# A change to a kernel

A Trainium2 kernel in Tile. Each change is traced through the code before it is run; then its result is given, and at the end why.

## The inputs

From the reference program:

~~~python
kernel_name = 'mk_prb_d2_jaxref_r8_5d6802'
~~~

The reference program's inputs, by name, type and shape:

~~~text
L0_attn_x: float32 [2, 512, 256]
L0_attn_rope_cache: float32 [512, 128]
L0_attn_position_ids: int32 [1, 512]
L0_attn_W_qkvz: float32 [256, 12288]
L0_attn_W_ba: float32 [256, 64]
L0_attn_conv_w: float32 [8192, 4]
L0_attn_dt_bias: float32 [32]
L0_attn_A_log: float32 [32]
L0_attn_norm_w: float32 [128]
L0_attn_W_out: float32 [4096, 256]
L0_ffn_w_gate_up: float32 [2048, 256]
L0_ffn_w_proj: float32 [256, 1024]
L1_attn_w_q: float32 [256, 256]
L1_attn_w_k: float32 [256, 64]
L1_attn_w_v: float32 [256, 64]
L1_attn_w_o: float32 [256, 256]
L1_attn_attn_norm_w: float32 [256]
L1_attn_moe_norm_w: float32 [256]
L1_attn_gate_w: float32 [256, 8]
L1_attn_w1: float32 [8, 256, 128]
L1_attn_w3: float32 [8, 256, 128]
L1_attn_w2: float32 [8, 128, 256]
L1_ffn_w1: float32 [1024, 256]
L1_ffn_b1: float32 [1024]
L1_ffn_w2: float32 [256, 1024]
L1_ffn_b2: float32 [256]
~~~

## The kernel

This version passes the check below. Parts that the changes do not touch are left out, as marked.

~~~python
import math
from contextlib import ExitStack, contextmanager, nullcontext
import numpy as np
import concourse.bass as bass
import concourse.tile as tile
from concourse import mybir
from concourse._compat import with_exitstack
F32 = mybir.dt.float32
F32R = mybir.dt.float32r
BF16 = mybir.dt.bfloat16
AF = mybir.ActivationFunctionType
ALU = mybir.AluOpType
AX = mybir.AxisListType
PSUM = bass.MemoryType.PSUM
DRAM = bass.MemoryType.DRAM
P = 128
D = 256
KD = D // P
B = 2
T = 512
N = B * T
HK = 16
HV = 32
NC = T // P
FF0 = 1024
FF1 = 1024
NH = 16
HD = 16
NE = 8
# ... lines 30 to 32 left out
class Pool:
    def __init__(self, g, pool):
        self.g, self.pool = g, pool
    def tile(self, shape, dtype, tag, name, bufs=None):
        t = self.pool.tile(shape, dtype, tag=tag, name=name, bufs=bufs) if bufs else self.pool.tile(shape, dtype, tag=tag, name=name)
        ring = self.g.rings.setdefault((id(self.pool), tag), [bufs or self.pool.bufs, []])
        ring[1].append(t.name)
        return t
def unit(nc):
    return nc.unit() if isinstance(nc, Plan) else nullcontext()
class Op:
    def __init__(self, engine):
        self.engine, self.calls, self.cost, self.lag = engine, [], 0.0, 0.0
        self.before = {}
class Recorder:
    def __init__(self, plan, engine, real):
        self.plan, self.engine, self.real = plan, engine, real
    def __getattr__(self, name):
        return lambda *args, **kwargs: self.plan.record(self.engine, name, getattr(self.real, name), args, kwargs)
class Plan:
    def __init__(self, g):
        self.g, self.ops, self.open, self.inside, self.last = g, [], None, 0, None
        self.seen, self.users = {}, {}
        for name, engine in (("tensor", "PE"), ("vector", "DVE"), ("scalar", "ACT"), ("gpsimd", "POOL"), ("sync", "SP")):
            setattr(self, name, Recorder(self, engine, getattr(g.real, name)))
    @contextmanager
    def unit(self):
        self.inside += 1
        yield
        self.inside -= 1
        if not self.inside:
            self.open = None
    def table(self, out, in_, func, **kw):
        op = self.scalar.activation(out, in_, func, **kw)
        if self.last:
            op.before.setdefault(self.last[0], False)
        if not self.last or self.last[1] != func:
            op.cost += 1290.0
        self.last = op, func
    def record(self, engine, name, call, args, kwargs):
        if self.inside and self.open and self.open.engine == engine:
            op = self.open
        else:
            op = Op(engine)
            self.ops.append(op)
        self.open = op if self.inside else None
        aps = [x for x in (*args, *kwargs.values()) if isinstance(x, bass.AP)]
        out = kwargs["out"] if "out" in kwargs else args[0]
        outs = [out] + [kwargs[k] for k in ("accum_out",) if k in kwargs]
        ins = [x for x in aps if not any(x is o for o in outs)]
        op.calls.append((call, args, kwargs))
        cost, lag = self.price(engine, name, out, ins, args, kwargs)
        op.cost += cost
        op.lag = max(op.lag, lag)
        for x in ins:
            self.touch(op, x, False)
        for x in outs:
            self.touch(op, x, True)
        return op
    def touch(self, op, x, writes):
        p, f = (0, 1), (0, 1)
        if x.space != DRAM:
            step, parts = x.ap[0]
            p0, f0 = divmod(x.offset, step)
            p = p0, p0 + parts
            if x.space != PSUM:
                f = f0, f0 + sum((n - 1) * s for s, n in x.ap[1:]) + 1
        past, kept = self.seen.get(x.name, ()), []
        for old in past:
            o, w, p1, f1 = old
            if p1[0] < p[1] and p[0] < p1[1] and f1[0] < f[1] and f[0] < f1[1] and o is not op:
                turns = writes or w or (x.space == PSUM and o.engine != op.engine)
                if turns and not (x.space == DRAM and writes and w):
                    op.before[o] = True
                if writes and x.space != DRAM and p[0] <= p1[0] and p1[1] <= p[1] and f[0] <= f1[0] and f1[1] <= f[1]:
                    continue
            kept.append(old)
        kept.append((op, writes, p, f))
        self.seen[x.name] = kept
        self.users.setdefault(x.name, {})[op] = None
    @staticmethod
    def price(engine, name, out, ins, args, kwargs):
        n = 1
        for s in out.shape[1:]:
            n *= s
        if name == "dma_start":
            return 480.0, 1000.0 + n * out.shape[0] * 4 / 115.0
        if engine == "PE":
            if name == "transpose":
                return 109.0, 250.0
            w, x = ins[0], ins[1]
            if w.dtype == F32R:
                return max(112.0, n / 2.2) + 14, 250.0
            side = max(w.shape[-1], x.shape[0])
            if side <= 32:
                return 32.0, 250.0
            if side <= 64:
                return 134.0, 250.0
            return 2 * max(n / 1.2 + 4, 107.0) * min(1.0, 1.16 * w.shape[-1] / P), 250.0
        psum = any(x.space == PSUM for x in (out, *ins))
        if engine == "DVE":
            if name == "transpose":
                return 464.0, 150.0
            if name == "scalar_tensor_tensor":
                return 125 + 1.04 * n, 150.0
            if name != "tensor_tensor" and not psum:
                return 65 + 0.66 * n, 150.0
            return 65 + 1.04 * n, 150.0
        if engine == "ACT":
            if "accum_out" in kwargs:
                return 366.0, 170.0
            scaled = any(isinstance(kwargs.get(k), bass.AP) for k in ("scale", "bias"))
            return 110 + 0.84 * n + 36 * scaled, 170.0
        if ALU.pow in args:
            return 160.0 * n + 340, 100.0
        if name == "affine_select":
            return 605.0, 125.0
        return 125 + 2.13 * n, 125.0
    def schedule(self):
        ops = self.ops
        place = {op: n for n, op in enumerate(ops)}
        for bufs, names in self.g.rings.values():
# ... lines 155 to 159 left out
        after = {op: [] for op in ops}
# ... lines 161 to 163 left out
        def gap(o, op):
            if not op.before[o] or o.engine == op.engine == "PE":
                return 0.0
            return min(o.lag, 115.0) if o.engine == op.engine else o.lag
# ... lines 168 to 191 left out
        return order
    def issue(self):
        with self.g.tc.manual_schedule():
            for op in self.schedule():
                for call, args, kwargs in op.calls:
                    call(*args, **kwargs)
def mm_group(nc, out, pairs):
    last = len(pairs) - 1
    with unit(nc):
        for n, (lhsT, rhs) in enumerate(pairs):
            nc.tensor.matmul(out, lhsT, rhs, start=n == 0, stop=n == last)
def split(nc, hi, lo, src, hi_engine=None, lo_engine=None):
    if hi_engine is None or hi_engine is nc.scalar:
        nc.scalar.copy(hi, src)
    else:
        hi_engine.tensor_copy(hi, src)
    (lo_engine or nc.gpsimd).tensor_tensor(lo, src, hi.bitcast(F32), ALU.subtract)
def mm_split(nc, out, pairs, start=True, stop=True):
    steps = []
    for (ah, al), (bh, bl) in pairs:
        if bl is not None:
            steps.append((ah, bl))
        steps.append((ah, bh))
        if al is not None:
            steps.append((al, bh))
    last = len(steps) - 1
    with unit(nc):
        for n, (lhsT, rhs) in enumerate(steps):
            nc.tensor.matmul(out, lhsT, rhs, start=start and n == 0, stop=stop and n == last)
def rsqrt(g, y, x):
    g.nc.gpsimd.tensor_tensor(y, x, g.half.to_broadcast(list(x.shape)), ALU.pow)
def token_layernorm(g, dst, src):
    nc = g.nc
    nt = src.shape[1]
    st = g.tmp.tile([P, nt, 6], F32, tag="bnst", name="bnst")
    mv = g.tmp.tile([P, nt, 2], F32, tag="bnmv", name="bnmv")
# ... lines 228 to 230 left out
    r = g.tmp.tile([P, nt], F32, tag="bnr", name="bnr")
# ... lines 232 to 235 left out
    return mv[:, :, 1], r
def channels(g, src, outs, tag="tr", seqs=range(B)):
    nc = g.nc
    for b in seqs:
        for k in range(KD):
            ps = g.psum(tag)
            for c in range(NC):
                nc.tensor.transpose(ps[:, c * P : (c + 1) * P], src[:, b * NC + c, k * P : (k + 1) * P], g.ident)
            outs(k, slice(b * T, (b + 1) * T), ps)
def ternary_groups(g, pool, wT, src, width, kt):
    nc = g.nc
    for k in range(kt):
        for c0 in range(0, width, T):
            w = min(T, width - c0)
            c = slice(c0, c0 + w)
            def t(name):
                return pool.tile([P, T], BF16, tag=name, name=name)[:, :w]
            raw = pool.tile([P, T], F32, tag="q_raw", name="q_raw", bufs=3)[:, :w]
# ... lines 254 to 267 left out
def ffn0(g, tp, table, acc, xh, xl, w_gu, w_proj):
    nc, tc = g.nc, g.tc
    nf, w = FF0 // P, 2 * P
    block = tp.tile([P, P], F32, tag="block", name="block", bufs=1)
    nc.sync.dma_start(out=block, in_=g.block)
    g.block64 = tp.tile([P, P], BF16, tag="blk", name="blk", bufs=1)
    nc.vector.tensor_copy(g.block64, block)
    guT = tp.tile([P, KD, 2 * FF0], F32R, tag="guT", name="guT", bufs=1)
    prT = tp.tile([P, nf, D], F32R, tag="prT", name="prT", bufs=1)
    ternary_groups(g, tp, guT, lambda k, c: w_gu[k * P : (k + 1) * P, c], 2 * FF0, KD)
    ternary_groups(g, tp, prT, lambda k, c: w_proj[k * P : (k + 1) * P, c], D, nf)
    def products():
        for n in range(N // w):
            t = slice(n * w, (n + 1) * w)
            hh = tp.tile([P, nf, w], F32R, tag="f0h", name="f0h")
            hl = tp.tile([P, nf, w], F32R, tag="f0l", name="f0l")
            tot = g.psum("lv")[0:1, :w]
            for f in range(nf):
# ... lines 286 to 289 left out
                h = tp.tile([P, w], F32, tag="f0s", name="f0s")
# ... lines 291 to 293 left out
                sq = tp.tile([P, w], F32, tag="f0q", name="f0q")
                nc.scalar.activation(sq, h, AF.Square)
                nc.tensor.matmul(tot, g.ones[:, 0:1], sq, start=f == 0, stop=f == nf - 1)
            r = tp.tile([1, w], F32, tag="f0r", name="f0r")
# ... lines 298 to 301 left out
            rc = tp.tile([P, 2], F32, tag="f0c", name="f0c")
# ... lines 303 to 312 left out
def gates(g, pool, table, xh, xl, w_ba, dt_bias, a_log):
    nc, tc = g.nc, g.tc
    nt = B * NC
    def keep(name):
        return pool.tile([P, nt, HV], F32, tag=name, name=name)
    beta, ngc, neg, kd, el = keep("beta"), keep("ngc"), keep("neg"), keep("kd"), keep("el")
    rows = g.dram.tile([B, 2, HV, T], F32, tag="rows", name="rows")
    with tc.tile_pool(name="gt", bufs=1) as tp:
        def t(name):
            return tp.tile([P, nt, HV], F32, tag=name, name=name)
        wba = tp.tile([P, KD, 2 * HV], F32, tag="wba", name="wba")
        nc.sync.dma_start(out=wba, in_=w_ba.rearrange("(k p) n -> p k n", p=P))
        wh = tp.tile([P, KD, 2 * HV], F32R, tag="wbah", name="wbah")
        wl = tp.tile([P, KD, 2 * HV], F32R, tag="wbal", name="wbal")
        split(nc, wh, wl, wba, lo_engine=nc.vector)
        dtb = tp.tile([P, HV], F32, tag="dtb", name="dtb")
        nc.sync.dma_start(out=dtb, in_=dt_bias.partition_broadcast(P))
        na = tp.tile([P, HV], F32, tag="na", name="na")
# ... lines 331 to 339 left out
        upper = tp.tile([P, P], F32, tag="upper", name="upper")
        after = tp.tile([P, P], F32, tag="after", name="after")
        nc.sync.dma_start(out=upper, in_=g.upper)
        nc.sync.dma_start(out=after, in_=g.after)
        def heads(x):
            return x.rearrange("p t (g r) -> p t g r", r=2)
# ... lines 346 to 352 left out
        table(e, e, AF.Ln, bias=g.one)
# ... lines 354 to 366 left out
        for b in range(B):
            for w, src in ((0, gc), (1, eg)):
                hc = tp.tile([P, HV, NC], F32, tag="hc", name="hc", bufs=2)
# ... lines 370 to 372 left out
                hr = tp.tile([P, P], F32, tag="hr", name="hr", bufs=2)
# ... lines 374 to 376 left out
def layer0(g, acc, a):
    nc, tc = g.nc, g.tc
    w_qkvz, w_out = a["w_qkvz"], a["w_out"]
    U = 2 * NC
    with ExitStack() as st:
        def pool(name, bufs, stack=st):
            return Pool(g, stack.enter_context(tc.tile_pool(name=name, bufs=bufs)))
        hp, wp, cp, yp, up = pool("split", 1), pool("gw", 1), pool("gc", 1), pool("gy", 2), pool("gu", 1)
        last = []
        def table(out, in_, func, **kw):
            if isinstance(nc, Plan):
                nc.table(out, in_, func, **kw)
                return
            with ExitStack() as after:
                while last:
                    after.enter_context(tc.issue_after(last.pop()))
                last.append(nc.scalar.activation(out, in_, func, **kw).ins)
        ff = st.enter_context(ExitStack())
        fp = pool("ff", 2, ff)
        xh = hp.tile([P, KD, N], F32R, tag="xh", name="xh")
        xl = hp.tile([P, KD, N], F32R, tag="xl", name="xl")
        xn = fp.tile([P, B * NC, D], F32, tag="f0h", name="xn0")
# ... lines 399 to 402 left out
        beta, ngc, neg, kd, el, rows = gates(g, cp, table, xh, xl, a["w_ba"], a["dt_bias"], a["a_log"])
        conv = cp.tile([P, 64, 4], F32, tag="conv", name="conv")
        nc.sync.dma_start(out=conv, in_=a["conv_w"])
        normw = cp.tile([P, 1], F32, tag="normw", name="normw")
        nc.sync.dma_start(out=normw, in_=a["norm_w"].unsqueeze(1))
        ws = {}
        def load(name, c0, width, bufs):
            pool = wp if name == "wk" else wl
            hi = pool.tile([P, KD, width], F32R, tag=f"{name}h", name=f"{name}h", bufs=bufs)
            lo = pool.tile([P, KD, width], F32R, tag=f"{name}l", name=f"{name}l", bufs=bufs)
            for c in range(0, width, 2 * P):
                raw = wp.tile([P, KD, 2 * P], F32, tag="raw", name="raw", bufs=2)
                nc.sync.dma_start(out=raw, in_=w_qkvz[:, c0 + c : c0 + c + 2 * P].rearrange("(k p) n -> p k n", p=P))
                split(nc, hi[:, :, c : c + 2 * P], lo[:, :, c : c + 2 * P], raw)
            ws[name] = hi, lo
        def convolved(name, group, b, dst):
            s = slice(b * T + group % 4 * P, b * T + (group % 4 + 1) * P)
            hi, lo = ws[name]
            ps = g.psum("mm")
            mm_split(nc, ps, [((xh[:, k, s], xl[:, k, s]), (hi[:, k, :], lo[:, k, :])) for k in range(KD)])
            tap = conv[:, group, :]
            nc.scalar.activation(dst, ps, AF.Identity, scale=tap[:, 3:4])
            for j in (1, 2, 3):
                nc.vector.scalar_tensor_tensor(dst[:, j:], ps[:, : T - j], tap[:, 3 - j : 4 - j], dst[:, j:], op0=ALU.mult, op1=ALU.add)
# ... lines 427 to 430 left out
        def chunk_rows(src):
            ps = g.psum("tr").rearrange("p (c d) -> p c d", c=NC)
            with unit(nc):
                for c in range(NC):
                    nc.tensor.transpose(ps[:, c, :], src[:, c * P : (c + 1) * P], g.ident)
            return ps
        def squares(dst, ps):
            with unit(nc):
                for c in range(NC):
                    nc.scalar.activation(ps[:, c, :], ps[:, c, :], AF.Square, accum_out=dst[:, c : c + 1])
        def started(h):
            seqs = heads[h] = [Seq() for b in range(B)]
            for b, s in enumerate(seqs):
                s.b, s.h, s.units = b, h, []
            return seqs
        def keys_pre(h, seqs):
            for s in seqs:
                s.k = yp.tile([P, T], F32, tag="k", name="k", bufs=7)
                convolved("wk", HK + h, s.b, s.k)
        def weights(h):
            if h + 2 < HK and (h + 2) % 4 == 0:
                load("wk", (HK // 4 + (h + 2) // 4) * 6 * P, T, 1)
            if h % 4 == 0:
                load("wq", h // 4 * 6 * P, T, 1)
            if h % 2 == 0:
                load("wv", (HK // 2 + h // 2) * 6 * P, T, 1)
            load("wz", h * 6 * P + T, 2 * P, 1)
        def decays(h, seqs):
            for s in seqs:
                b = s.b
                s.units = []
                for r in range(2):
                    u = Unit()
                    u.s, u.r, u.vh = s, r, 2 * h + r
                    u.e = up.tile([P, NC, P], F32, tag="e", name="e", bufs=12)
# ... lines 466 to 470 left out
        def keys_norm(h, seqs):
            for s in seqs:
                ps = chunk_rows(s.k)
                s.rows = yp.tile([P, NC, P], F32, tag="krows", name="krows", bufs=6)
                nc.scalar.copy(s.rows, ps)
                s.ss = up.tile([P, NC], F32, tag="kss", name="kss", bufs=6)
                squares(s.ss, ps)
        def keys_decay(h, seqs):
            for s in seqs:
                b = s.b
                cols = slice(b * NC, (b + 1) * NC)
                rk = up.tile([P, NC], F32, tag="rk", name="rk", bufs=2)
                r2 = up.tile([P, NC], F32, tag="r2", name="r2", bufs=2)
                s.rinv = up.tile([P, NC], F32, tag="rinv", name="rinv", bufs=6)
# ... lines 485 to 488 left out
                s.c = up.tile([P, NC, 2], F32, tag="cc", name="cc", bufs=6)
                s.nc = up.tile([P, NC, 2], F32, tag="ncc", name="ncc", bufs=6)
                s.ckd = up.tile([P, NC, 2], F32, tag="ckd", name="ckd", bufs=6)
# ... lines 492 to 500 left out
                s.nt = up.tile([P, U, P], F32, tag="nt", name="nt", bufs=4)
# ... lines 502 to 506 left out
        def base_load(seqs):
            scr = g.dram.tile([B, U, 4, 32, 32], F32, tag="scr1", name="scr1", bufs=2)
            for s in seqs:
                for m in range(4):
                    d = slice(32 * m, 32 * m + 32)
                    nc.sync.dma_start(out=scr[s.b, :, m].rearrange("u j i -> j u i"), in_=s.nt[d, :, d])
            nb = up.tile([P, 32, 32], F32, tag="nb", name="nb", bufs=1)
            for two in range(2):
                nc.sync.dma_start(out=nb[64 * two : 64 * two + 64].rearrange("p j i -> p (j i)"), in_=scr.rearrange("b u m j i -> (b u m) (j i)"))
            return nb
        def base(nb):
            xc = up.tile([P, 16, 32], F32, tag="xc", name="xc", bufs=1)
            nc.sync.dma_start(out=xc.rearrange("p q i -> p (q i)"), in_=g.eyes)
            tmp = up.tile([P, 136], F32, tag="xtmp", name="xtmp", bufs=1)
# ... lines 521 to 526 left out
            scr = g.dram.tile([B, U, 4, 16, 2, 32], F32, tag="scr2", name="scr2", bufs=2)
# ... lines 528 to 530 left out
        def inverse(h, seqs, scr):
# ... lines 532 to 542 left out
            for s in seqs:
                xt, x, nt = s.xt, s.x, s.nt
                s.a = ul.tile([P, U, 32], F32, tag="a", name="a32", bufs=2)
# ... lines 546 to 562 left out
            for s in seqs:
                s.a = ul.tile([P, U, 64], F32, tag="a", name="a64", bufs=2)
# ... lines 565 to 574 left out
        def queries(h, s):
            ps = g.psum("mm").rearrange("p (c i) -> p c i", c=NC)
            with unit(nc):
                for c in range(NC):
                    d = slice(c * P, (c + 1) * P)
                    nc.tensor.matmul(ps[:, c, :], s.k[:, d], s.q[:, d], start=True, stop=True)
            for u in s.units:
                nc.vector.tensor_tensor(u.e, u.e, ps, ALU.mult)
        def values(u):
            ps = chunk_rows(u.v)
            u.vb = ul.tile([P, NC, P], F32, tag="vb", name="vb", bufs=6)
            nc.vector.tensor_tensor(u.vb, ps, u.s.rinv.unsqueeze(2).to_broadcast([P, NC, P]), ALU.mult)
        def started_queries(s):
            s.qg = ul.tile([P, 2, T - P], F32, tag="qg", name="qg", bufs=2)
            nc.sync.dma_start(out=s.qg, in_=rows[s.b, 1, 2 * s.h : 2 * s.h + 2, P:].unsqueeze(0).to_broadcast([P, 2, T - P]))
            nc.gpsimd.tensor_tensor(s.qg, s.qg, s.q[:, P:].unsqueeze(1).to_broadcast([P, 2, T - P]), ALU.mult)
        def scan(s, c):
            t8 = s.b * NC + c
            d = slice(c * P, (c + 1) * P)
            def t2(name, bufs):
                return ul.tile([P, 2, P], F32, tag=name, name=name, bufs=bufs)
            def ps4():
                return g.psum("sc").rearrange("p (w r i) -> p w r i", w=2, r=2)
# ... lines 598 to 629 left out
        def finish(h, seqs):
            ps = g.psum("lv")
            for s in seqs:
                nc.scalar.activation(s.q, s.q, AF.Square, scale=math.sqrt(1e-6) * P)
                for u in s.units:
                    u.sq = ul.tile([P, T], F32, tag="vb", name="zsq", bufs=6)
# ... lines 636 to 644 left out
            rows = ul.tile([P, T], F32, tag="a", name="zrow", bufs=2)
# ... lines 646 to 651 left out
            tot = ul.tile([P, B, 2, NC], F32, tag="tot", name="tot", bufs=2)
# ... lines 653 to 655 left out
        def project(h, seqs, tot):
            f = ul.tile([P, B, 2, NC], F32, tag="ftok", name="ftok", bufs=2)
            flat = [x.rearrange("p b r c -> p (b r c)") for x in (f, tot)]
            rsqrt(g, *flat)
            return f
# ... lines 661 to 674 left out
        def out_weights(h):
            w = yl.tile([P, 2, D], F32, tag="wo", name="wo", bufs=2)
            nc.sync.dma_start(out=w, in_=w_out[h])
            nc.vector.tensor_scalar(w, w, normw, None, op0=ALU.mult)
            wo[h] = w
        def keys(h, seqs):
            if not seqs[0].units:
                decays(h, seqs)
            keys_norm(h, seqs)
            keys_decay(h, seqs)
            return base_load(seqs)
# ... lines 686 to 700 left out
        for n in range(nxt):
            x = zp.tile([P, U, P], F32, tag=f"xt{n}", name=f"xt{n}")
            nc.gpsimd.memset(x, 0.0)
            xts.append(x)
        for n in range(2):
            x = zp.tile([P, U, 64], F32, tag=f"xb{n}", name=f"xb{n}")
# ... lines 707 to 711 left out
        for h in range(HK):
# ... lines 713 to 716 left out
            for s in cur:
                s.q = vp.tile([P, T], F32, tag="q", name="q", bufs=4)
                convolved("wq", h, s.b, s.q)
                for u in s.units:
                    u.v = vp.tile([P, T], F32, tag="v", name="v", bufs=4)
# ... lines 722 to 730 left out
            for s in cur:
                t = slice(s.b * T, (s.b + 1) * T)
                s.z = yl.tile([P, 2, T], F32, tag="z", name="z", bufs=4)
# ... lines 734 to 765 left out
def top2(g, pool, table, index, hm, gw):
    nc = g.nc
    nt = B * NC
    ps = g.psum("mm")[:, : nt * NE].rearrange("p (t e) -> p t e", e=NE)
# ... lines 770 to 772 left out
    def te(name):
        return pool.tile([P, nt, NE], F32, tag=name, name=name)
    def t1(name):
        return pool.tile([P, nt], F32, tag=name, name=name)
    def over(x):
        return x.unsqueeze(2).to_broadcast([P, nt, NE])
# ... lines 779 to 785 left out
    def best(name):
        v, at, one, first = t1(f"{name}v"), te(f"{name}a"), te(f"{name}o"), t1(f"{name}f")
        nc.vector.tensor_reduce(v, p, AX.X, ALU.max)
        nc.vector.tensor_tensor(at, p, over(v), ALU.is_equal)
        nc.vector.scalar_tensor_tensor(at, at, -100.0, index.unsqueeze(1).to_broadcast([P, nt, NE]), op0=ALU.mult, op1=ALU.add)
        nc.vector.tensor_reduce(first, at, AX.X, ALU.min)
        nc.vector.tensor_tensor(one, at, over(first), ALU.is_equal)
        return v, one
# ... lines 794 to 801 left out
    c = pool.tile([P, NE, nt], F32, tag="gc", name="gcw")
    nc.vector.tensor_tensor(c.rearrange("p e t -> p t e"), o1, o2, ALU.add)
    pt = g.psum("mm")[: nt * NE, :P]
    nc.tensor.transpose(pt, c.rearrange("p e t -> p (e t)"), g.ident)
    cs = pool.tile([nt * NE, P], F32, tag="gcs", name="gcs")
    nc.vector.tensor_copy(cs, pt)
    rows = g.dram.tile([NE, N], F32, tag="erows", name="erows")
    nc.sync.dma_start(out=rows.rearrange("e (t p) -> (e t) p", p=P), in_=cs)
    return rows
def layer1(g, out, acc, a):
    nc, tc = g.nc, g.tc
    nt, nf = B * NC, FF1 // P
    with ExitStack() as st:
        def pool(name, bufs=1, stack=st, **kw):
            return stack.enter_context(tc.tile_pool(name=name, bufs=bufs, **kw))
        wp, cp, sp = pool("l1w"), pool("l1"), pool("l1s", 2)
        last = []
        def table(out, in_, func, **kw):
            with tc.issue_after(last.pop()) if last else nullcontext():
                last.append(nc.scalar.activation(out, in_, func, **kw).ins)
        def const(name):
            c = wp.tile([P, CONSTS[name].shape[1]], F32, tag=name, name=name)
            nc.sync.dma_start(out=c, in_=getattr(g, name))
            return c
        def column(name, src, k):
            c = wp.tile([P, k], F32, tag=name, name=name)
            nc.sync.dma_start(out=c, in_=src.rearrange("(k p) -> p k", p=P))
            return c
        def loaded(pool, name, src, shape):
            hi = pool.tile([P, *shape], F32R, tag=f"{name}h", name=f"{name}h")
            lo = pool.tile([P, *shape], F32R, tag=f"{name}l", name=f"{name}l")
            for n in range(shape[0]):
                raw = pool.tile([P, *shape[1:]], F32, tag=f"{name}r", name=f"{name}r", bufs=2)
                nc.sync.dma_start(out=raw, in_=src(n))
                split(nc, hi[:, n], lo[:, n], raw)
            return hi, lo
        def ternary_whole(dst, src, kt, width):
            n = kt * width
            raw = wp.tile([P, kt, width], F32, tag="x2", name="tw")
            nc.sync.dma_start(out=raw, in_=src.rearrange("(k p) n -> p k n", p=P))
            f = raw.rearrange("p a b -> p (a b)")
            ab = wp.tile([P, n], BF16, tag="twa", name="twa")
            s = sp.tile([P, 1], F32, tag="tws", name="tws")
# ... lines 845 to 847 left out
            hi = sp.tile([P, 1], F32, tag="twh", name="twh")
            lo = sp.tile([P, 1], F32, tag="twl", name="twl")
# ... lines 850 to 853 left out
        f1 = wp.tile([P, KD, FF1], F32R, tag="f1", name="f1")
        f2 = wp.tile([P, nf, D], F32R, tag="f2", name="f2")
        ternary_whole(f1, a["f1"], KD, FF1)
        ternary_whole(f2, a["f2"], nf, D)
        wqkv = wp.tile([P, KD, D + 8 * HD], F32, tag="wqkv", name="wqkv")
        nc.sync.dma_start(out=wqkv, in_=a["w_qkv"].rearrange("(k p) n -> p k n", p=P))
        anw = column("anw", a["anorm_w"], KD)
        wqh = wp.tile([P, KD, D + 8 * HD], F32R, tag="wqh", name="wqh")
        wql = wp.tile([P, KD, D + 8 * HD], F32R, tag="wql", name="wql")
# ... lines 863 to 868 left out
        b2s = wp.tile([P, D], F32, tag="b2s", name="b2s")
# ... lines 870 to 873 left out
        cmask = wp.tile([P, P], BF16, tag="cmask", name="cmask")
        nc.vector.tensor_copy(cmask, below)
        identb = wp.tile([P, P], BF16, tag="identb", name="identb")
        nc.vector.tensor_copy(identb, g.ident)
        xn = cp.tile([P, nt, D], F32, tag="xn1", name="xn1")
        xh = cp.tile([P, KD, N], F32R, tag="xh1", name="xh1")
        xl = cp.tile([P, KD, N], F32R, tag="xl1", name="xl1")
        at = st.enter_context(ExitStack())
        ap = pool("l1a", 1, at)
        qs = [ap.tile([P, NH // 2, T], F32R, tag=f"qs{b}", name=f"qs{b}") for b in range(B)]
        ks = [ap.tile([P, 2, 4, T], F32R, tag=f"ks{b}", name=f"ks{b}") for b in range(B)]
        v = ap.tile([P, nt, 4, 32], F32, tag="v", name="v")
        nc.gpsimd.memset(v[:, :, :, HD : HD + 1], 1.0)
        nc.gpsimd.memset(v[:, :, :, HD + 1 :], 0.0)
        for b in range(B):
            nc.gpsimd.memset(ks[b][64:, 0].bitcast(F32), 0.0)
            nc.gpsimd.memset(ks[b][:64, 1].bitcast(F32), 0.0)
        qt = at.enter_context(ExitStack())
        qp = pool("l1q", 1, qt)
        q3s, k3s = [], []
        for n in range(2):
            q3 = qp.tile([P, NH, 64], F32R, tag=f"q3{n}", name=f"q3{n}")
            k3 = qp.tile([P, 4, 2, 64], F32R, tag=f"k3{n}", name=f"k3{n}")
            nc.gpsimd.memset(q3[:, :, 48:].bitcast(F32), 0.0)
            nc.gpsimd.memset(k3[:, :, :, 50:].bitcast(F32), 0.0)
            nc.gpsimd.memset(k3[:, :, :, 48:50].bitcast(F32), -1.0)
            q3s.append(q3)
            k3s.append(k3)
        def normed(b):
            i0 = b * NC
            i = slice(i0, i0 + NC)
            var, r0 = token_layernorm(g, xn[:, i], acc[:, i])
            channels(g, xn, lambda k, t, ps: split(nc, xh[:, k, t], xl[:, k, t], ps, lo_engine=nc.vector), "mm", [b])
            r = sp.tile([P, NC], F32, tag="rms1", name="rms1")
            nc.vector.tensor_tensor(r, r0, r0, ALU.mult)
            nc.vector.tensor_tensor(r, r, var, ALU.mult)
            nc.vector.tensor_scalar(r, r, 1e-5, None, op0=ALU.add)
            rsqrt(g, r, r)
            ar = qp.tile([P, NC, 2, 8], F32, tag="ar", name="ar", bufs=2)
            for w, x in ((0, cos), (1, sin)):
                nc.vector.tensor_tensor(ar[:, :, w, :], x, r.unsqueeze(2).to_broadcast([P, NC, 8]), ALU.mult)
            for c in range(NC):
                nc.vector.tensor_tensor(acc[:, i0 + c, :], acc[:, i0 + c, :], b2s, ALU.add)
            return r, ar
        def qkv(b, c, r, ar):
            i = b * NC + c
            t, tc_ = slice(i * P, (i + 1) * P), slice(c * P, (c + 1) * P)
            q3, k3 = q3s[i % 2], k3s[i % 2]
            ps = g.psum("mm")[:, : D + 8 * HD]
            mm_split(nc, ps, [((xh[:, k, t], xl[:, k, t]), (wqh[:, k, :], wql[:, k, :])) for k in range(KD)])
            nc.scalar.activation(v[:, i, :, :HD], ps[:, D + 4 * HD :].rearrange("p (h d) -> p h d", d=HD), AF.Identity, scale=r[:, c : c + 1])
            x = ps[:, : D + 4 * HD].rearrange("p (h i two) -> p h i two", two=2, i=8)
            nh = NH + 4
            xc = qp.tile([P, nh, 8, 2], F32, tag="xc", name="xc", bufs=2)
            xs = qp.tile([P, nh, 8, 2], F32, tag="xs", name="xs", bufs=2)
            for dst, w in ((xc, 0), (xs, 1)):
                nc.vector.tensor_tensor(dst, x, ar[:, c, w, :].unsqueeze(1).unsqueeze(3).to_broadcast([P, nh, 8, 2]), ALU.mult)
            nc.gpsimd.tensor_tensor(xc[:, :, :, 0], xc[:, :, :, 0], xs[:, :, :, 1], ALU.subtract)
            nc.gpsimd.tensor_tensor(xc[:, :, :, 1], xc[:, :, :, 1], xs[:, :, :, 0], ALU.add)
            rot = xc.rearrange("p h i two -> p h (i two)")
            qr, kr = rot[:, :NH], rot[:, NH:]
            nc.scalar.copy(q3[:, :, :HD], qr)
            nc.scalar.copy(q3[:, :, HD : 2 * HD], qr)
            nc.vector.tensor_tensor(q3[:, :, 2 * HD : 3 * HD], qr, q3[:, :, :HD].bitcast(F32), ALU.subtract)
            kr2 = kr.unsqueeze(2).to_broadcast([P, 4, 2, HD])
            nc.scalar.copy(k3[:, :, :, :HD], kr2)
            nc.scalar.copy(k3[:, :, :, 2 * HD : 3 * HD], kr2)
            nc.vector.tensor_tensor(k3[:, :, :, HD : 2 * HD], kr2, k3[:, :, :, :HD].bitcast(F32), ALU.subtract)
            for n0, src in ((0, q3), (4, q3), (None, k3)):
                pt = g.psum("tr").rearrange("p (n t) -> p n t", n=4)
                s = src.rearrange("p a b -> p (a b)") if src is q3 else src.rearrange("p a b c -> p (a b c)")
                for n in range(4):
                    m = (n0 or 0) + n
                    nc.tensor.transpose(pt[:, n, :], s[:, m * P : (m + 1) * P].bitcast(F32), g.ident)
                if n0 is None:
                    nc.scalar.copy(ks[b][:64, 0, :, tc_], pt[:64])
                    nc.vector.tensor_copy(ks[b][64:, 1, :, tc_], pt[64:])
                elif n0:
                    nc.vector.tensor_copy(qs[b][:, n0 : n0 + 4, tc_], pt)
                else:
                    nc.scalar.copy(qs[b][:, n0 : n0 + 4, tc_], pt)
        def ffn1(n):
            w = 2 * P
            t = slice(n * w, (n + 1) * w)
            hh = cp.tile([P, nf, w], F32R, tag="f1h", name="f1h")
            hl = cp.tile([P, nf, w], F32R, tag="f1l", name="f1l")
            for f in range(0, nf, 2):
                ps = g.psum("mm").rearrange("p (f t) -> p f t", f=2)
                h = sp.tile([P, 2, w], F32, tag="f1g", name="f1g")
                for k2 in range(2):
                    c = slice((f + k2) * P, (f + k2 + 1) * P)
                    mm_split(nc, ps[:, k2, :], [((f1[:, k, c], None), (xh[:, k, t], xl[:, k, t])) for k in range(KD)])
                for k2 in range(2):
                    table(h[:, k2, :], ps[:, k2, :], AF.Gelu, bias=b1s[:, f + k2 : f + k2 + 1])
                split(nc, hh[:, f : f + 2, :], hl[:, f : f + 2, :], h, hi_engine=nc.gpsimd, lo_engine=nc.vector)
            ps = g.psum("mm").rearrange("p (c d) -> p c d", c=2)
            for c in range(2):
                d = slice(c * P, (c + 1) * P)
                mm_split(nc, ps[:, c, :], [((hh[:, f, d], hl[:, f, d]), (f2[:, f, :], None)) for f in range(nf)])
            i = slice(2 * n, 2 * n + 2)
            nc.vector.tensor_tensor(acc[:, i, :], ps, acc[:, i, :], ALU.add)
        def maxima(b, kv):
            m = aq.tile([P, NC, 4], F32, tag="m", name="m")
            mp = aq.tile([P, NC, 4, 2], F32R, tag="mp", name="mp")
            for c in range(NC):
                w = (c + 1) * P
                for h4 in range(4):
                    ps = g.psum("lv")[:, :w]
                    nc.tensor.matmul(ps, qs[b][:, 2 * kv + h4 // 2, c * P : w], ks[b][:, h4 % 2, kv, :w], start=True, stop=True)
                    nc.vector.tensor_tensor_reduce(ps, ps, causal[:, T - w :], 1.0, -3e38, ALU.add, ALU.max, m[:, c, h4 : h4 + 1])
            nc.gpsimd.tensor_copy(mp[:, :, :, 0], m)
            nc.gpsimd.tensor_tensor(mp[:, :, :, 1], m, mp[:, :, :, 0].bitcast(F32), ALU.subtract)
            pt = g.psum("lv")[:8]
            for c in range(NC):
                nc.tensor.transpose(pt[:, c * P : (c + 1) * P], mp[:, c].rearrange("p h w -> p (h w)").bitcast(F32), g.ident)
            mt = aq.tile([8, T], F32R, tag="mt", name="mt")
            nc.scalar.copy(mt, pt)
            for hh in range(2):
                for w in range(2):
                    p = 64 * hh + 48 + w
                    nc.sync.dma_start(out=qs[b][p : p + 1, 2 * kv : 2 * kv + 2, :].bitcast(F32), in_=mt[2 * hh + w :: 4, :].bitcast(F32))
        def attention(b, kv, ao):
            po = g.psum("sc")
            for j in range(NC):
                w = T - j * P
                per = T // w
                e = aq.tile([P, 4, T], F32, tag="e1", name="e1")[:, :, :w]
                for h0 in range(0, 4, per):
                    ps = g.psum("tr")[:, : per * w].rearrange("p (h t) -> p h t", h=per)
                    for h4 in range(h0, h0 + per):
                        nc.tensor.matmul(ps[:, h4 - h0, :], ks[b][:, h4 % 2, kv, j * P : (j + 1) * P], qs[b][:, 2 * kv + h4 // 2, j * P :], start=h4 == h0, stop=False)
                    nc.tensor.matmul(ps[:, :, :P], identb, cmask.unsqueeze(1).to_broadcast([P, per, P]), start=False, stop=True)
                    table(e[:, h0 : h0 + per, :], ps, AF.Exp)
                with ExitStack() as after:
                    for h4 in (3, 2, 1, 0):
                        m = nc.tensor.matmul(po[32 * h4 : 32 * h4 + 32, j * P :], v[:, b * NC + j, kv, :], e[:, h4, :], start=j == 0, stop=j == NC - 1)
                        after.enter_context(tc.issue_after(m.ins))
            os = aq.tile([P, T], F32, tag="os", name="os")
            nc.vector.tensor_copy(os, po)
            pt = g.psum("mm").rearrange("p (c h d) -> p c h d", c=NC, d=32)
            for c in range(NC):
                nc.tensor.transpose(pt[:, c].rearrange("p h d -> p (h d)"), os[:, c * P : (c + 1) * P], g.ident)
            rs = aq.tile([P, NC, 4], F32, tag="rs", name="rs")
            nc.vector.reciprocal(rs, pt[:, :, :, HD])
            for c in range(NC):
                d = ao[:, c, kv * 4 * HD : (kv + 1) * 4 * HD].rearrange("p (h d) -> p h d", d=HD)
                nc.vector.tensor_tensor(d, pt[:, c, :, :HD], rs[:, c, :].unsqueeze(2).to_broadcast([P, 4, HD]), ALU.mult)
        def attended(b, ao):
            aoh = aq.tile([P, KD, T], F32R, tag="aoh", name="aoh", bufs=1)
            aol = aq.tile([P, KD, T], F32R, tag="aol", name="aol", bufs=1)
            for k in range(KD):
                pt = g.psum("mm")
                for c in range(NC):
                    nc.tensor.transpose(pt[:, c * P : (c + 1) * P], ao[:, c, k * P : (k + 1) * P], g.ident)
                split(nc, aoh[:, k, :], aol[:, k, :], pt, lo_engine=nc.vector)
            for c in range(0, NC, 2):
                ps = g.psum("mm").rearrange("p (c d) -> p c d", c=2)
                for n in range(2):
                    d = slice((c + n) * P, (c + n + 1) * P)
                    mm_split(nc, ps[:, n, :], [((aoh[:, k, d], aol[:, k, d]), (woh[:, k, :], wol[:, k, :])) for k in range(KD)])
                i = slice(b * NC + c, b * NC + c + 2)
                nc.vector.tensor_tensor(x2[:, i, :], ps, xn[:, i, :], ALU.add)
# ... lines 1036 to 1039 left out
        qt.close()
        aq = pool("l1b", 2, at)
        x2 = wp.tile([P, nt, D], F32, tag="x2", name="x2")
        ffn1(0)
        ffn1(1)
        groups = [(b, kv) for b in range(B) for kv in range(4)]
        ahead = 2
        aos = [aq.tile([P, NC, D], F32, tag="ao", name="ao") for b in range(B)]
        for n in range(len(groups) + ahead):
            if n < len(groups):
                maxima(*groups[n])
            if n >= ahead:
                b, kv = groups[n - ahead]
                attention(b, kv, aos[b])
                if kv == 3:
                    attended(b, aos[b])
        at.close()
        mp, mq = pool("l1m"), pool("l1n", 2)
        gwh, gwl = loaded(mp, "gw", lambda n: a["gate_w"][n * P : (n + 1) * P, :], [KD, NE])
        w1h, w1l = loaded(mp, "w1", lambda n: a["w1"][n].rearrange("(k p) i -> p k i", p=P), [NE, KD, P])
        w3h, w3l = loaded(mp, "w3", lambda n: a["w3"][n].rearrange("(k p) i -> p k i", p=P), [NE, KD, P])
        w2h, w2l = loaded(mp, "w2", lambda n: a["w2"][n], [NE, D])
        r2 = sp.tile([P, nt], F32, tag="rms", name="rms")
        for i in range(nt):
            j = sp.tile([P, D], F32, tag="junk", name="junk")
# ... lines 1065 to 1068 left out
        mh = mp.tile([P, KD, N], F32R, tag="mh", name="mh")
        ml = mp.tile([P, KD, N], F32R, tag="ml", name="ml")
# ... lines 1071 to 1073 left out
        def weighted(k, t, ps):
            nc.scalar.activation(mh[:, k, t], ps, AF.Identity, scale=mnw[:, k : k + 1])
            nc.vector.scalar_tensor_tensor(ml[:, k, t], ps, mnw[:, k : k + 1], mh[:, k, t].bitcast(F32), op0=ALU.mult, op1=ALU.subtract)
        channels(g, hm, weighted, "mm")
        rows = top2(g, mp, table, index, (mh, ml), (gwh, gwl))
        ffn1(2)
        ffn1(3)
        for b in range(B):
# ... lines 1082 to 1084 left out
            for e in range(NE):
                cw = mq.tile([P, T], F32, tag="cw", name="cw")
# ... lines 1087 to 1090 left out
                x = mq.tile([P, T], F32, tag="f1g", name="ea")
# ... lines 1092 to 1094 left out
                ah = mq.tile([P, T], F32R, tag="eh", name="eh")
                al = mq.tile([P, T], F32R, tag="el", name="el")
# ... lines 1097 to 1100 left out
            for c in range(NC):
                i = b * NC + c
                o = mq.tile([P, D], F32, tag="o", name="o")
                nc.vector.tensor_tensor(o, pos[c // 2][:, c % 2, :], acc[:, i, :], ALU.add)
                nc.sync.dma_start(out=out[i * P : (i + 1) * P, :], in_=o)
@with_exitstack
def tile_two_layers(ctx: ExitStack, tc: tile.TileContext, a, out):
    nc = tc.nc
    g = Ctx()
    g.nc, g.real, g.tc, g.rings = nc, nc, tc, {}
    cp = ctx.enter_context(tc.tile_pool(name="const", bufs=1))
    xp = ctx.enter_context(tc.tile_pool(name="acts", bufs=1))
    g.tmp = ctx.enter_context(tc.tile_pool(name="tmp", bufs=2))
    g.dram = Pool(g, ctx.enter_context(tc.tile_pool(name="dram", bufs=1, space=DRAM)))
    nt = B * NC
    acc = xp.tile([P, nt, D], F32, tag="acc", name="acc")
    nc.sync.dma_start(out=acc, in_=a["x"].rearrange("(t p) d -> p t d", p=P))
    at, first = 0, sum(c.shape[1] for n, c in CONSTS.items() if n in FIRST)
    allc = cp.tile([P, first], F32, tag="allc", name="allc")
    nc.sync.dma_start(out=allc, in_=a["consts"][:, :first])
    for n, c in CONSTS.items():
        w = c.shape[1]
        setattr(g, n, allc[:, at : at + w] if n in FIRST else a["consts"][:, at : at + w])
        at += w
    for n, v in (("eps5", 1e-5), ("eps6", 1e-6), ("eps_f32", float(np.finfo(np.float32).eps)), ("one", 1.0), ("half", -0.5)):
        c = cp.tile([P, 1], F32, tag=n, name=n)
        nc.vector.memset(c, v)
        setattr(g, n, c)
    pp = Pool(g, ctx.enter_context(tc.tile_pool(name="psum", bufs=2, space=PSUM)))
    g.psum = lambda tag: pp.tile([P, T], F32, tag=tag, name=tag, bufs=2)
    layer0(g, acc, a)
    layer1(g, out, acc, a)
# ... lines 1133 to 1150 left out
def _rope():
    half = HD // 2
    inv = (np.float32(1.0) / np.float32(10000.0) ** (np.arange(half, dtype=np.float32) / np.float32(half))).astype(np.float32)
    ang = np.arange(T, dtype=np.float32)[:, None] * inv[None, :]
    t = np.stack([np.cos(ang), np.sin(ang)])
    return t.reshape(2, NC, P, half).transpose(2, 0, 1, 3).reshape(P, -1)
CONSTS = _consts()
FIRST = ("ident", "ones")
# ... lines 1159 to 1186 left out
def kernel(**inputs):
# ... lines 1188 to 1190 left out
    arrays, args = {}, {}
    for name, v in _layout(inputs).items():
        arrays[f"in_{name}"] = v
        args[name] = nc.dram_tensor(f"in_{name}", v.shape, mybir.dt.from_np(v.dtype), kind="ExternalInput").ap()
    out = nc.dram_tensor("out_0", (N, D), F32, kind="ExternalOutput").ap()
# ... lines 1196 to 1201 left out
~~~

## The check

Each version is built for the chip and then run in the instruction-level simulator with its race detector on. The run must end, and the outputs must be finite and agree with the reference within bounds. A version can fail by a data race, a semaphore race, a deadlock, NaN or inf, wrong values, a read of memory that it has not written, or a refusal by the build. The simulator fills memory that was never written with NaN and refuses most reads of bytes that still belong to an earlier tile. Tile gives a tile its slot at its first write; tiles of one tag take their slots in the order in which the code first writes them, while other ready work may be reordered; a deadlock over slots is found when the kernel is built.

## Change 1, to the kernel above

~~~diff
--- before.py
+++ after.py
@@ -79,6 +79,8 @@
         aps = [x for x in (*args, *kwargs.values()) if isinstance(x, bass.AP)]
         out = kwargs["out"] if "out" in kwargs else args[0]
         outs = [out] + [kwargs[k] for k in ("accum_out",) if k in kwargs]
+        if name == "tensor_tensor_reduce":
+            outs.append(args[-1])
         ins = [x for x in aps if not any(x is o for o in outs)]
         op.calls.append((call, args, kwargs))
         cost, lag = self.price(engine, name, out, ins, args, kwargs)
@@ -813,12 +815,22 @@
     nt, nf = B * NC, FF1 // P
     with ExitStack() as st:
         def pool(name, bufs=1, stack=st, **kw):
-            return stack.enter_context(tc.tile_pool(name=name, bufs=bufs, **kw))
+            return Pool(g, stack.enter_context(tc.tile_pool(name=name, bufs=bufs, **kw)))
         wp, cp, sp = pool("l1w"), pool("l1"), pool("l1s", 2)
         last = []
         def table(out, in_, func, **kw):
+            if isinstance(nc, Plan):
+                nc.table(out, in_, func, **kw)
+                return
             with tc.issue_after(last.pop()) if last else nullcontext():
                 last.append(nc.scalar.activation(out, in_, func, **kw).ins)
+        def planned():
+            nonlocal nc
+            nc = g.nc = Plan(g)
+        def issued():
+            nonlocal nc
+            nc.issue()
+            nc = g.nc = g.real
         def const(name):
             c = wp.tile([P, CONSTS[name].shape[1]], F32, tag=name, name=name)
             nc.sync.dma_start(out=c, in_=getattr(g, name))
@@ -888,12 +900,11 @@
         for b in range(B):
             nc.gpsimd.memset(ks[b][64:, 0].bitcast(F32), 0.0)
             nc.gpsimd.memset(ks[b][:64, 1].bitcast(F32), 0.0)
-        qt = at.enter_context(ExitStack())
-        qp = pool("l1q", 1, qt)
+        aq = pool("l1b", 2, at)
         q3s, k3s = [], []
         for n in range(2):
-            q3 = qp.tile([P, NH, 64], F32R, tag=f"q3{n}", name=f"q3{n}")
-            k3 = qp.tile([P, 4, 2, 64], F32R, tag=f"k3{n}", name=f"k3{n}")
+            q3 = aq.tile([P, NH, 64], F32R, tag="ao", name="q3")
+            k3 = aq.tile([P, 4, 2, 64], F32R, tag="os", name="k3")
             nc.gpsimd.memset(q3[:, :, 48:].bitcast(F32), 0.0)
             nc.gpsimd.memset(k3[:, :, :, 50:].bitcast(F32), 0.0)
             nc.gpsimd.memset(k3[:, :, :, 48:50].bitcast(F32), -1.0)
@@ -909,7 +920,7 @@
             nc.vector.tensor_tensor(r, r, var, ALU.mult)
             nc.vector.tensor_scalar(r, r, 1e-5, None, op0=ALU.add)
             rsqrt(g, r, r)
-            ar = qp.tile([P, NC, 2, 8], F32, tag="ar", name="ar", bufs=2)
+            ar = aq.tile([P, NC, 2, 8], F32, tag="ar", name="ar", bufs=2)
             for w, x in ((0, cos), (1, sin)):
                 nc.vector.tensor_tensor(ar[:, :, w, :], x, r.unsqueeze(2).to_broadcast([P, NC, 8]), ALU.mult)
             for c in range(NC):
@@ -924,8 +935,8 @@
             nc.scalar.activation(v[:, i, :, :HD], ps[:, D + 4 * HD :].rearrange("p (h d) -> p h d", d=HD), AF.Identity, scale=r[:, c : c + 1])
             x = ps[:, : D + 4 * HD].rearrange("p (h i two) -> p h i two", two=2, i=8)
             nh = NH + 4
-            xc = qp.tile([P, nh, 8, 2], F32, tag="xc", name="xc", bufs=2)
-            xs = qp.tile([P, nh, 8, 2], F32, tag="xs", name="xs", bufs=2)
+            xc = aq.tile([P, nh, 8, 2], F32, tag="mt", name="xc")
+            xs = aq.tile([P, nh, 8, 2], F32, tag="e1", name="xs")
             for dst, w in ((xc, 0), (xs, 1)):
                 nc.vector.tensor_tensor(dst, x, ar[:, c, w, :].unsqueeze(1).unsqueeze(3).to_broadcast([P, nh, 8, 2]), ALU.mult)
             nc.gpsimd.tensor_tensor(xc[:, :, :, 0], xc[:, :, :, 0], xs[:, :, :, 1], ALU.subtract)
@@ -984,8 +995,9 @@
             nc.gpsimd.tensor_copy(mp[:, :, :, 0], m)
             nc.gpsimd.tensor_tensor(mp[:, :, :, 1], m, mp[:, :, :, 0].bitcast(F32), ALU.subtract)
             pt = g.psum("lv")[:8]
-            for c in range(NC):
-                nc.tensor.transpose(pt[:, c * P : (c + 1) * P], mp[:, c].rearrange("p h w -> p (h w)").bitcast(F32), g.ident)
+            with unit(nc):
+                for c in range(NC):
+                    nc.tensor.transpose(pt[:, c * P : (c + 1) * P], mp[:, c].rearrange("p h w -> p (h w)").bitcast(F32), g.ident)
             mt = aq.tile([8, T], F32R, tag="mt", name="mt")
             nc.scalar.copy(mt, pt)
             for hh in range(2):
@@ -1000,19 +1012,20 @@
                 e = aq.tile([P, 4, T], F32, tag="e1", name="e1")[:, :, :w]
                 for h0 in range(0, 4, per):
                     ps = g.psum("tr")[:, : per * w].rearrange("p (h t) -> p h t", h=per)
-                    for h4 in range(h0, h0 + per):
-                        nc.tensor.matmul(ps[:, h4 - h0, :], ks[b][:, h4 % 2, kv, j * P : (j + 1) * P], qs[b][:, 2 * kv + h4 // 2, j * P :], start=h4 == h0, stop=False)
-                    nc.tensor.matmul(ps[:, :, :P], identb, cmask.unsqueeze(1).to_broadcast([P, per, P]), start=False, stop=True)
+                    with unit(nc):
+                        for h4 in range(h0, h0 + per):
+                            nc.tensor.matmul(ps[:, h4 - h0, :], ks[b][:, h4 % 2, kv, j * P : (j + 1) * P], qs[b][:, 2 * kv + h4 // 2, j * P :], start=h4 == h0, stop=False)
+                        nc.tensor.matmul(ps[:, :, :P], identb, cmask.unsqueeze(1).to_broadcast([P, per, P]), start=False, stop=True)
                     table(e[:, h0 : h0 + per, :], ps, AF.Exp)
-                with ExitStack() as after:
-                    for h4 in (3, 2, 1, 0):
-                        m = nc.tensor.matmul(po[32 * h4 : 32 * h4 + 32, j * P :], v[:, b * NC + j, kv, :], e[:, h4, :], start=j == 0, stop=j == NC - 1)
-                        after.enter_context(tc.issue_after(m.ins))
+                with unit(nc):
+                    for h4 in range(4):
+                        nc.tensor.matmul(po[32 * h4 : 32 * h4 + 32, j * P :], v[:, b * NC + j, kv, :], e[:, h4, :], start=j == 0, stop=j == NC - 1)
             os = aq.tile([P, T], F32, tag="os", name="os")
             nc.vector.tensor_copy(os, po)
             pt = g.psum("mm").rearrange("p (c h d) -> p c h d", c=NC, d=32)
-            for c in range(NC):
-                nc.tensor.transpose(pt[:, c].rearrange("p h d -> p (h d)"), os[:, c * P : (c + 1) * P], g.ident)
+            with unit(nc):
+                for c in range(NC):
+                    nc.tensor.transpose(pt[:, c].rearrange("p h d -> p (h d)"), os[:, c * P : (c + 1) * P], g.ident)
             rs = aq.tile([P, NC, 4], F32, tag="rs", name="rs")
             nc.vector.reciprocal(rs, pt[:, :, :, HD])
             for c in range(NC):
@@ -1037,9 +1050,8 @@
             n = normed(b)
             for c in range(NC):
                 qkv(b, c, *n)
-        qt.close()
-        aq = pool("l1b", 2, at)
         x2 = wp.tile([P, nt, D], F32, tag="x2", name="x2")
+        planned()
         ffn1(0)
         ffn1(1)
         groups = [(b, kv) for b in range(B) for kv in range(4)]
@@ -1053,12 +1065,14 @@
                 attention(b, kv, aos[b])
                 if kv == 3:
                     attended(b, aos[b])
+        issued()
         at.close()
         mp, mq = pool("l1m"), pool("l1n", 2)
         gwh, gwl = loaded(mp, "gw", lambda n: a["gate_w"][n * P : (n + 1) * P, :], [KD, NE])
         w1h, w1l = loaded(mp, "w1", lambda n: a["w1"][n].rearrange("(k p) i -> p k i", p=P), [NE, KD, P])
         w3h, w3l = loaded(mp, "w3", lambda n: a["w3"][n].rearrange("(k p) i -> p k i", p=P), [NE, KD, P])
         w2h, w2l = loaded(mp, "w2", lambda n: a["w2"][n], [NE, D])
+        planned()
         r2 = sp.tile([P, nt], F32, tag="rms", name="rms")
         for i in range(nt):
             j = sp.tile([P, D], F32, tag="junk", name="junk")
@@ -1103,6 +1117,7 @@
                 o = mq.tile([P, D], F32, tag="o", name="o")
                 nc.vector.tensor_tensor(o, pos[c // 2][:, c % 2, :], acc[:, i, :], ALU.add)
                 nc.sync.dma_start(out=out[i * P : (i + 1) * P, :], in_=o)
+        issued()
 @with_exitstack
 def tile_two_layers(ctx: ExitStack, tc: tile.TileContext, a, out):
     nc = tc.nc
@@ -1110,7 +1125,7 @@
     g.nc, g.real, g.tc, g.rings = nc, nc, tc, {}
     cp = ctx.enter_context(tc.tile_pool(name="const", bufs=1))
     xp = ctx.enter_context(tc.tile_pool(name="acts", bufs=1))
-    g.tmp = ctx.enter_context(tc.tile_pool(name="tmp", bufs=2))
+    g.tmp = Pool(g, ctx.enter_context(tc.tile_pool(name="tmp", bufs=2)))
     g.dram = Pool(g, ctx.enter_context(tc.tile_pool(name="dram", bufs=1, space=DRAM)))
     nt = B * NC
     acc = xp.tile([P, nt, D], F32, tag="acc", name="acc")
~~~

### Trace

1. Hunks in order.
- `record`: for `tensor_tensor_reduce`, `args[-1]` joins `outs`.
- `layer1` `pool`: returns the `Pool` wrapper; `table` gains a `Plan` branch; `planned`/`issued` swap `nc` and `g.nc`.
- `qp` goes away and `aq` opens before the q/k work. `q3` takes tag `ao`, `k3` tag `os`, `xc` tag `mt`, `xs` tag `e1`; `ar` stays, now in `aq`.
- `maxima`: the four transposes into `pt` (tag `lv`) go into a unit.
- `attention`: score matmuls plus mask in one unit (tag `tr`); the four `po` matmuls (tag `sc`) in a unit, now in order 0..3; the `os` transposes in a unit.
- `planned()` before `ffn1(0)` and `issued()` before `at.close()`; a second pair from `r2` to the output DMAs.
- `g.tmp` is wrapped in `Pool`.

2. Wrapper and names. `Pool.tile(shape, dtype, tag, name, bufs)` takes every printed call in `layer1`, including `pool.tile(..., bufs=2)` in `loaded`. `planned` declares `nonlocal nc`, a local of `layer1`, so `maxima`, `attention`, `ffn1` and `attended` see the plan; `top2` and `channels` read `g.nc`, which is also set. The omitted part of `token_layernorm` cannot be checked, but its printed `g.tmp.tile(..., tag=, name=)` calls match the signature.

3. Sizes per partition. `q3` is 16*64*4 = 4096 B against `ao` 4*256*4 = 4096 B. `k3` is 4*2*64*4 = 2048 B against `os` 2048 B. `xc` is 20*16*4 = 1280 B under `mt` 2048 B; `xs` 1280 B under `e1` 8192 B. Only `ar`, 2 x 256 B, enlarges the old `aq`. Growth is small and the whole total cannot be formed.

4. Do the reused tags lose data? `q3s` holds two tiles in two `ao` slots, both rewritten through `qkv` before the plan. `aos` are the third and fourth tiles of `ao`, first written by the `tensor_tensor` in `attention`, after all `qkv` transposes were issued. The releases come from accesses already traced, so these slots turn over properly.

5. The new `outs` line. The call ends `ALU.add, ALU.max, m[:, c, h4 : h4 + 1])`, so `args[-1]` is the `m` slice. `ps` appears as out and in, the same object, and is touched as a write, which orders it after the matmul. The `nc.gpsimd.tensor_copy(mp[:, :, :, 0], m)` reads all of `m` and therefore follows all 16 reduces.

6. `po` unit. At j=0 the matmuls start over columns 0..511 on partitions 0, 32, 64, 96; at j=1 they add to columns 128..511; at j=3 to 384..511 with `stop`. `touch` gives a PSUM access `f = (0, 1)`, so the units order as write after write. The zero region, as the Trainium skill's PSUM page states, is bank by written quadrants, so each head's start leaves the others' bits. The reversed head order changes nothing.

7. Score unit. At j=0, `per` is 1: one start, then the mask with `stop=True`. At j=2, w=256, per=2: h4=h0 starts and clears the bank's bits, h4=h0+1 overwrites where clear, then the mask adds. At j=3, per=4. Being one unit, nothing comes between. In `ffn1`, the two starts in one bank belong to two whole units in sequence; the first is complete when the second clears bits. Neither place is at fault.

8. Next, what `touch` records for the `mt` chain. The write is `nc.scalar.copy(mt, pt)` with `mt` [8, 512]: first dimension step 512, count 8, offset 0. So p=(0, 8), f=(0, 512).

The reads are `in_=mt[2 * hh + w :: 4, :].bitcast(F32)`. The slice has first dimension step 4*512 = 2048, count 2, and offset (2*hh+w)*512. `touch` computes `p0, f0 = divmod(x.offset, step)`:
- hh=0, w=0: offset 0, p=(0, 2), f=(0, 512).
- hh=0, w=1: offset 512, divmod by 2048 gives p0=0, f0=512, so f=(512, 1024).
- hh=1, w=0: f=(1024, 1536).
- hh=1, w=1: f=(1536, 2048).

The overlap test needs `f1[0] < f[1] and f[0] < f1[1]`. For w=1: 512 < 512 is false. Three of the four DMAs get no `before` edge to the copy that fills `mt`.

9. Does another edge hold those three DMAs? Their destinations are `qs[b][p : p + 1, 2 * kv : 2 * kv + 2, :]` at p=49, 112, 113. The earlier `maxima` matmuls read all 128 partitions of that `qs` range, so the DMAs come after those matmuls. The four destinations are distinct partitions, so they do not order each other, and the w=0 DMA does not hold the rest. The attention matmuls come later and order only themselves. The ring rule over `mt` is in lines left out; what its name lists can express is that users of a newer tile follow users of an older one, which does not put a tile's reader behind its own writer.

10. Could program order save it? After the last `maxima` matmul (c=3, h4=3) come, by dependence: the DVE reduce, two GpSimd ops on `mp`, the transpose unit, then the copy. The three DMAs are ready before this chain finishes, and SP has little other planned work here. The picking rule in `schedule` is left out; its use of `lag`, `cost` and `before` shows a list schedule by readiness, for which a ready DMA on a free engine goes ahead. If it kept strict program order the plan would reorder nothing.

11. What an early DMA meets. `issue` replays calls inside `manual_schedule` in the planned order, and Tile derives dependencies from that order. The DMA is then a read of an `mt` tile with no earlier write. Tile gives the slot at first write, so at that point the bytes belong to nobody, or to the earlier `xc` tile, which shares tag `mt`. That is a read of another tile's or unwritten bytes. Were the read tolerated, the max rows of `qs` would be wrong or NaN.

12. Remaining places. In the second plan, `rows` in DRAM gets f=(0, 1) for all accesses, so a read after the write is ordered. `table` in `ffn1` and `attention` chains activations through `self.last`, and no call sits inside a unit. Other partition slices printed in the plans (`[:8]`, `[: nt * NE, :P]`, `po[32 * h4 ...]`) step one row, so `divmod` is right for them.

13. Weighing. The one fault found is the strided-partition `mt` read, whose recorded extent misses its writer for three of every four DMAs in all eight groups. It is expected first in the first `maxima` group issued. The forecast is a read of bytes not yet written or still another tile's; a build error at that read or NaN is the lesser alternative. A pass would need the unseen scheduler to keep those DMAs behind the copy by chance every time.

Verdict before the run: it reads memory that it has not written, or goes out of bounds (chance of passing: 10 in 100).

### Result

The version read memory that it had not written, or went out of bounds.

~~~text
RuntimeError: Attempt to read data for sbuf tensor mt_14215 (id: 1582) accessed memory that's potentially conflicting with
  - z_3704 (line 37, id: 1413)
  - z_3796 (line 37, id: 1461)
  - xc_14101 (line 37, id: 1561)
~~~

## Trying a fix

Step 8 found this fault: the strided `mt[2 * hh + w :: 4, :]` reads lose their writer. `mt_14215` was read while its bytes could still belong to `xc_14101`, `z_3704` and `z_3796`. The repair makes each row pair adjacent; no other printed partition slice is strided.

~~~diff
--- before.py
+++ after.py
@@ -985,6 +985,6 @@
             nc.vector.tensor_tensor(acc[:, i, :], ps, acc[:, i, :], ALU.add)
         def maxima(b, kv):
-            m = aq.tile([P, NC, 4], F32, tag="m", name="m")
-            mp = aq.tile([P, NC, 4, 2], F32R, tag="mp", name="mp")
+            m = aq.tile([P, NC, 2, 2], F32, tag="m", name="m")
+            mp = aq.tile([P, NC, 2, 2, 2], F32R, tag="mp", name="mp")
             for c in range(NC):
                 w = (c + 1) * P
@@ -992,5 +992,5 @@
                     ps = g.psum("lv")[:, :w]
                     nc.tensor.matmul(ps, qs[b][:, 2 * kv + h4 // 2, c * P : w], ks[b][:, h4 % 2, kv, :w], start=True, stop=True)
-                    nc.vector.tensor_tensor_reduce(ps, ps, causal[:, T - w :], 1.0, -3e38, ALU.add, ALU.max, m[:, c, h4 : h4 + 1])
+                    nc.vector.tensor_tensor_reduce(ps, ps, causal[:, T - w :], 1.0, -3e38, ALU.add, ALU.max, m[:, c, h4 % 2, h4 // 2 : h4 // 2 + 1])
             nc.gpsimd.tensor_copy(mp[:, :, :, 0], m)
             nc.gpsimd.tensor_tensor(mp[:, :, :, 1], m, mp[:, :, :, 0].bitcast(F32), ALU.subtract)
@@ -998,5 +998,5 @@
             with unit(nc):
                 for c in range(NC):
-                    nc.tensor.transpose(pt[:, c * P : (c + 1) * P], mp[:, c].rearrange("p h w -> p (h w)").bitcast(F32), g.ident)
+                    nc.tensor.transpose(pt[:, c * P : (c + 1) * P], mp[:, c].rearrange("p h w q -> p (h w q)").bitcast(F32), g.ident)
             mt = aq.tile([8, T], F32R, tag="mt", name="mt")
             nc.scalar.copy(mt, pt)
@@ -1004,5 +1004,6 @@
                 for w in range(2):
                     p = 64 * hh + 48 + w
-                    nc.sync.dma_start(out=qs[b][p : p + 1, 2 * kv : 2 * kv + 2, :].bitcast(F32), in_=mt[2 * hh + w :: 4, :].bitcast(F32))
+                    r0 = 4 * hh + 2 * w
+                    nc.sync.dma_start(out=qs[b][p : p + 1, 2 * kv : 2 * kv + 2, :].bitcast(F32), in_=mt[r0 : r0 + 2, :].bitcast(F32))
         def attention(b, kv, ao):
             po = g.psum("sc")
~~~

Row `4*hh + 2*w + h4//2` now holds each value, so every DMA reads two adjacent rows with step 512. `touch` records columns (0, 512) and partitions (0, 2), (2, 4), (4, 6) or (6, 8), all overlapping the copy. Sizes and DMA count are unchanged. The new risk is a wrong permutation or a refused four-dimensional GpSimd pattern, both unlikely. The larger risk is a fault in the unseen ring rule or the second plan that the early read hid. Chance of passing: 70 in 100.

The patched version passed the check.

The run confirms that adjacent row pairs close the fault and that the permuted `m` and `mp` build and give right values; the patched version was not run on a chip. The patch cures the fault, adds no order beyond what the data needs and gives up no part of the change. `Plan.touch` still takes its row from `step`, so a later strided partition slice would be misrecorded; its `divmod` is the other place to mend.

## Why change 1 failed

The deciding rule, that a read must not meet bytes of an earlier tile, comes from the check. Before change 1 `layer1` was not planned, so Tile traced the copy into `mt` ahead of the DMAs and ordered them itself, whatever `touch` would have recorded.

A chip would be harmed too (not run): Tile builds waits from the replayed order, so a DMA replayed ahead of the copy gets no wait on it. By the Trainium skill's DMA page the DMA engines wait on no semaphore, only the issuing sequencer does, so stale bytes could enter `qs`.

The trace in hindsight. Step 8 decided it; its offsets, ranges and the count of three in four DMAs recompute correctly, and step 9 finds no other edge in the printed lines. Step 11 foresaw `xc` as the earlier owner; it did not foresee the `z` tiles.

Step 10 rested on left-out lines of `schedule`: that a ready DMA goes ahead of the copy was inferred. The failing run bears it out, and the patched version, which changes only the row layout and so the recorded ranges, passes. Step 13's claim that the first group is met first stays open. No second fault showed behind this one.

To carry over. When code moves under a scheduler that computes its own overlaps, work out the recorded ranges of every strided-partition slice, such as `mt[2 * hh + w :: 4, :]`, and check that each still meets the recorded range of every access to the same bytes that it must be ordered with: its writer, and any later write over what it reads.
